# A change to a kernel

A Trainium2 kernel in raw Bass for eight cores. Each change is traced through the code before it is run; then its result is given, and at the end why.

## The inputs

From the reference program:

~~~python
kernel_name = 'mk_conv_preact_d2_conv_nchw2048_r2_bb03f7'
~~~

The reference program's inputs, by name, type and shape, before any split over the cores:

~~~text
x: float32 [4, 1024, 32, 32]
L0_conv_w_hw: float32 [32, 32, 1, 1]
L0_conv_b_hw: float32 [32]
L0_conv_gn_w: float32 [32]
L0_conv_gn_b: float32 [32]
L0_conv_w_b1: float32 [32, 32, 3, 3]
L0_conv_b_b1: float32 [32]
L0_conv_a_b1: float32 [1]
L0_conv_w_b2: float32 [32, 32, 3, 3]
L0_conv_b_b2: float32 [32]
L0_conv_a_b2: float32 [1]
L0_conv_w_cat: float32 [32, 64, 1, 1]
L0_conv_b_cat: float32 [32]
L1_conv_w_hw: float32 [32, 32, 1, 1]
L1_conv_b_hw: float32 [32]
L1_conv_gn_w: float32 [32]
L1_conv_gn_b: float32 [32]
L1_conv_w_b1: float32 [32, 32, 3, 3]
L1_conv_b_b1: float32 [32]
L1_conv_a_b1: float32 [1]
L1_conv_w_b2: float32 [32, 32, 3, 3]
L1_conv_b_b2: float32 [32]
L1_conv_a_b2: float32 [1]
L1_conv_w_cat: float32 [32, 64, 1, 1]
L1_conv_b_cat: float32 [32]
~~~

## The kernel

This version passes the check below. Parts that the changes do not touch are left out, as marked.

~~~python
from contextlib import ExitStack
import numpy as np
import concourse.bass as bass
from concourse import mybir
from concourse.alu_op_type import AluOpType as ALU
ACT = mybir.ActivationFunctionType
F32 = mybir.dt.float32
F16 = mybir.dt.float16
BF16 = mybir.dt.bfloat16
I32 = mybir.dt.int32
AX = mybir.AxisListType
CORES = 8
P = 128
B, CH, H, W = 4, 1024, 32, 32
CG = 32
G = P // CG
NPIX = H * W
TILES = B * CH // P // CORES
EPS = 1e-5
LAYERS = 2
LAST = LAYERS * TILES - 1
GX = 256
SHIFTS = (-1, 0, 1, 3)
PITCH = W + 2
LEAD = 2
SLOTS = H + 1
PADDED = LEAD + SLOTS * PITCH + 2
CONV_BASE = (0, -1)
CONV_DX = ((-1, 0, 1), (-2, 0, 2))
CONV_BLOCKS = ((0, 1, 2, None), (0, None, 1, 2))
HALF = NPIX // 2
HROWS = H // 2
VEC = ("b_hw", "gn_w", "gn_b", "b_b1", "b_b2", "b_cat", "a_b1", "a_b2")
NV = len(VEC)
C_CONV = NV
N_SMALL = C_CONV + 2 * 3 * CG
C_CATN = 0
C_CATT = 2 * P
N_CAT = 4 * P
REPS = 3
HLS = 3
class Inst:
    def __init__(self, n):
        self.n = n
    def __add__(self, d):
        return Inst(self.n + d)
    def __sub__(self, d):
        return Inst(self.n - d)
    @property
    def live(self):
        return 0 <= self.n <= LAST
    @property
    def layer(self):
        return self.n // TILES
    @property
    def parity(self):
        return self.n % 2
    @property
    def tile(self):
        return self.n % TILES
    @property
    def before(self):
        return Inst(self.n - TILES)
    @property
    def after(self):
        return Inst(self.n + TILES)
    def done(self, per=1):
        return (self.n + 1) * per
    @property
    def whole(self):
        return [(self.n + 1, slice(0, NPIX))]
    @property
    def parts(self):
        if self.n < LAST:
            return self.whole
        return [(self.n + 1 + i, slice(i * HALF, (i + 1) * HALF)) for i in range(2)]
def half(stage, i):
    def on_half(n):
        stage(n, n.parts[i:i + 1])
    return on_half
def run_steps(prologue, order, epilogue):
    ahead = set()
    for stage, n in prologue:
        stage(Inst(n))
        ahead.add((stage, n))
    for n in range(LAST):
        for stage, offset in order:
            if Inst(n + offset).live and (stage, n + offset) not in ahead:
                stage(Inst(n + offset))
    for stage, offset in epilogue:
        stage(Inst(LAST + offset))
def build(nc, x_in, par_in, hw_in, cat_in, out):
    with ExitStack() as ctx:
        def sb(name, shape, dt=F32):
            return ctx.enter_context(nc.sbuf_tensor(name, shape, dt))
        def psum(name, shape):
            return ctx.enter_context(nc.psum_tensor(name, shape, F32))
        sems = {}
        def sem(name):
            if name not in sems:
                sems[name] = ctx.enter_context(nc.semaphore(name))
            return sems[name]
# ... lines 103 to 112 left out
        def col(name, la, k=None):
            return single[name][:, la:la + 1] if k is None else pair[name][:, la, k:k + 1]
# ... lines 115 to 119 left out
        ones_all = sb("ones_all", [P, P])
# ... lines 121 to 138 left out
        rep = [sb(f"rep{i}", [P, G, 2, PADDED], F16) for i in range(REPS)]
# ... lines 140 to 153 left out
        SM = {}
        def sm(name, n, width=1):
            if name not in SM:
                SM[name] = (sum(w for _, w in SM.values()), width)
            at, w = SM[name]
            assert at + w <= 48
            return small[:, n.n % 4, at:at + w]
        keep = sb("keep", [P, TILES])
        mt = sb("mt", [P, TILES])
        zps = [psum(f"zps{k}", [P, NPIX]) for k in range(2)]
        wps = psum("wps", [P, NPIX])
        sps = psum("sps", [P, 512])
        hps = psum("hps", [P, 512])
        LARGEST, LARGEST_CAT, SHARES = slice(0, 2 * LAYERS), slice(4, 4 + LAYERS), slice(8, 8 + 2 * LAYERS)
        HW_OUT = slice(0, 2 * H)
        MEAN, VAR, LOGIT, KAPPA = slice(0, 1), slice(4, 5), slice(8, 9), slice(12, 13)
        MOMENTS = slice(VAR.start, VAR.start + 2)
        def weights_bank(n):
            return zps[0] if n.n == LAST else wps
        def sum_of(n):
            return pre[0] if n.n == LAST else wsum
        def share_bank(n):
            return sps if n.n == LAST else hps
        def img(ap):
            return ap.rearrange("p (h w) -> p h w", w=W)
        def need(eng, name, n, per=1):
            if n.live:
                eng.wait_ge(sem(name), n.done(per))
        def sum_x(n):
            return sm("mom", n, 2)[:, 0:1]
        def sum_sq(n):
            return sm("mom", n, 2)[:, 1:2]
        def need_sums(eng, n):
            if n.layer == 0:
                need(eng, "sx", n)
            else:
                need(eng, "xnew", n.before)
        COPIES = [(g, s) for s in range(len(SHIFTS)) for g in range(G)]
        FIRST_BLOCKS = G * (len(SHIFTS) - 1)
        def need_first_blocks(eng, n):
            eng.wait_ge(sem(f"rep{n.n % REPS}"), 16 * (n.n // REPS + 1) * FIRST_BLOCKS)
        def need_last_block(eng, n):
            eng.wait_ge(sem(f"rep_last{n.n % REPS}"), 16 * (n.n // REPS + 1) * G)
        def x_of(n):
            return xin[n.tile] if n.layer == 0 else xmid[n.tile]
        FIRST_HALVES = [(f"load0_{i}", slice(i * HALF, (i + 1) * HALF)) for i in range(2)]
        def need_x(eng, n):
            if n.layer == 0:
                for name in (s for s, _ in FIRST_HALVES) if n.n == 0 else (f"load{n.tile}",):
                    eng.wait_ge(sem(name), 16)
            else:
                need(eng, "xnew", n.before)
        def replicate(eng, n):
            need(eng, "l", n)
            need(eng, "z2", n - REPS)
            eng.wait_ge(sem("pads"), HLS + 2 * REPS)
            src, dst = hl[n.n % HLS], rep[n.n % REPS]
            for g, s in COPIES:
                shift = SHIFTS[s]
                r0 = max(0, shift - 1)
                r1 = min(H, H + shift)
                at = LEAD + (r0 - shift + 1) * PITCH
                size = (r1 - r0) * PITCH
                eng.dma_start(
                    dst[s * CG:(s + 1) * CG, g, :, at:at + size],
                    src[g * CG:(g + 1) * CG, :, r0 * PITCH:r0 * PITCH + size],
                ).then_inc(sem(f"rep_last{n.n % REPS}" if s == len(SHIFTS) - 1 else f"rep{n.n % REPS}"), 16)
        block = ctx.enter_context(nc.Block())
        @block.sync
        def _(sp):
            for half_sem, at in FIRST_HALVES:
                sp.dma_start(xin[0][:, at], x_in[0][:, at]).then_inc(sem(half_sem), 16)
            sp.dma_start(par[:], par_in).then_inc(sem("par"), 16)
            def load(n):
                sp.dma_start(xin[n.tile][:], x_in[n.tile]).then_inc(sem(f"load{n.tile}"), 16)
            def load_hw(n):
                sp.dma_start(w_hw[:], hw_in).then_inc(sem("w_hw"), 16)
            def load_cat(n):
                sp.dma_start(w_cat[:], cat_in).then_inc(sem("w_cat"), 16)
            def replicate_all(n):
                replicate(sp, n)
            def store(n):
                if n.layer == 1:
                    for i, (count, at) in enumerate(n.parts):
                        if n.n == LAST - 1:
                            sp.wait_ge(sem("fin_pool"), 1)
                        else:
                            sp.wait_ge(sem("fin"), count - TILES - (n.n == LAST))
                        sp.dma_start(out[n.tile][:, at], yout[n.tile][:, at]).then_inc(sem(f"store{n.tile}_{i}"), 16)
            run_steps([(load, 1), (load_hw, 0), (load, 2), (load_cat, 0), (load, 3), (replicate_all, 0), (replicate_all, 1)],
                      [(replicate_all, 2), (store, -2)],
                      [(store, -2), (store, -1), (store, 0)])
            for n in range(TILES, LAST + 1):
                for i, _ in enumerate(Inst(n).parts):
                    sp.wait_ge(sem(f"store{n % TILES}_{i}"), 16)
        @block.gpsimd
        def _(pool):
            g = nc.gpsimd
            chain = [0]
            def then(ins):
                chain[0] += 1
                ins.then_inc(sem("setup_pool"), 1)
                pool.wait_ge(sem("setup_pool"), chain[0])
            then(g.memset(ones_blk[:], 0.0))
            for i in range(G):
                at = slice(i * CG, (i + 1) * CG)
                g.memset(ones_blk[at, at], 1.0).then_inc(sem("blocks"), 1)
            pool.wait_ge(sem("blocks"), G)
            g.memset(ones_all[:], 1.0).then_inc(sem("ones_all"), 1)
            g.memset(nums[:, 0:1], -0.5)
            g.memset(nums[:, 1:2], 0.5)
# ... lines 265 to 272 left out
            for i in range(REPS):
                g.memset(rep[i][:, :, :, 0:head], 0.0).then_inc(sem("pads"), 1)
                g.memset(rep[i][:, :, :, tail:PADDED], 0.0).then_inc(sem("pads"), 1)
            def deviation(n):
                need(pool, "veps", n)
                g.tensor_tensor(sm("rs", n, 2), sm("veps", n, 2), nums[:, 0:2], ALU.pow).then_inc(sem("rs"), 1)
                need(pool, "rs", n)
                g.tensor_tensor(sm("nmr", n), sm("negm", n), sm("rs", n, 2)[:, 0:1], ALU.mult).then_inc(sem("nmr"), 1)
            def normalise(n):
                need(pool, "xnew", n - 4)
                need(pool, "wsum", n - 3)
                g.tensor_scalar(gx[n.n % 4][:], x_of(n)[:], sm("negm", n), sm("rs", n, 2)[:, 0:1],
                                ALU.add, ALU.mult).then_inc(sem("gx"), 1)
            def half_scale(n):
                g.tensor_tensor(sm("hr", n), sm("rs", n, 2)[:, 0:1], nums[:, 4:5], ALU.mult).then_inc(sem("hr"), 1)
            def low(n):
                need(pool, "gx", n)
                need(pool, "h", n)
                dst = hl[n.n % HLS][:, :, :].rearrange("p e (h w) -> p e h w", w=PITCH)
                g.tensor_tensor(dst[:, 1, :, 0:W], img(gx[n.n % 4][:]), dst[:, 0, :, 0:W],
                                ALU.subtract).then_inc(sem("l"), 1)
            def scale_blocks(n):
                pool.wait_ge(sem("bases"), 1)
                for la in range(LAYERS):
                    g.tensor_scalar(v12_blk[:, la], ones_blk[:], col("v12", la), 0.0, ALU.mult, ALU.add).then_inc(sem("v12_blk"), 1)
                    g.tensor_scalar(v12_hi[:, la], ones_blk[:], col("v12", la), 0.0, ALU.mult, ALU.add).then_inc(sem("v12_blk"), 1)
            def scale_bases(n):
                for la in range(LAYERS):
                    g.tensor_scalar(v_blk[:, la], ones_blk[:], col("v_base", la), 0.0, ALU.mult, ALU.add).then_inc(sem("v_blk"), 1)
            def gate_columns(n):
                need(pool, "thw", n)
                g.tensor_scalar(colp1[n.n % 4][:], thw[n.n % 4][:, H:2 * H], 1.0, 1.0, ALU.add,
                                ALU.mult).then_inc(sem("colp1"), 1)
                need(pool, "colp1", n)
                need(pool, "gate", n - 2)
                need(pool, "gx", n)
                need(pool, "pre_c", n - 2)
                cols = colp1[n.n % 4][:].unsqueeze(1).broadcast_to([P, H, W])
                g.tensor_tensor(img(gate1[n.parity][:]), img(gx[n.n % 4][:]), cols, ALU.mult).then_inc(sem("gate1"), 1)
            def gate_mean(n):
                need(pool, "gate", n)
                g.tensor_tensor(sm("negmu", n), sm("gsum", n), nums[:, 2:3], ALU.mult).then_inc(sem("negmu"), 1)
            def gate_rstd(n):
                need(pool, "sqg", n)
                g.tensor_tensor(sm("vg", n), sm("gsq", n), nums[:, 3:4], ALU.add).then_inc(sem("vg"), 1)
                need(pool, "vg", n)
                g.tensor_tensor(sm("rg", n), sm("vg", n), nums[:, 0:1], ALU.pow).then_inc(sem("rg"), 1)
                need(pool, "rg", n)
                if n.n == 0:
                    pool.wait_ge(sem("bases"), 1)
                g.tensor_tensor(sm("rwv", n), sm("rg", n), col("gn_w_v", n.layer), ALU.mult).then_inc(sem("rwv"), 1)
                g.tensor_tensor(sm("rw", n), sm("rg", n), col("gn_w_n", n.layer), ALU.mult).then_inc(sem("rw"), 1)
                need(pool, "rw", n)
                need(pool, "negmu", n)
                g.tensor_scalar(sm("shift", n), sm("rw", n), sm("negmu", n), vec["gn_b"][n.layer],
                                ALU.mult, ALU.add).then_inc(sem("shift"), 1)
            def totals(n):
                g.tensor_scalar(sm("cx", n), sm("negm", n), float(NPIX), sum_x(n),
                                ALU.mult, ALU.add).then_inc(sem("cx"), 1)
# ... lines 332 to 336 left out
                else:
                    slot = slice(n.tile, n.tile + 1)
                    pool.wait_ge(sem("keep"), n.tile + 1)
                    g.tensor_scalar(mt[:, slot], keep[:, slot], sm("negm", n), 0.5 / GX,
                                    ALU.subtract, ALU.mult).then_inc(sem("mty"), 1)
# ... lines 342 to 344 left out
                if n.n == 0:
                    pool.wait_ge(sem("weights"), 1)
                scales = pair["scale"][:, n.layer]
                g.tensor_tensor(sm("gs", n, 2), scales, sm("gsumx", n).broadcast_to([P, 2]), ALU.mult).then_inc(sem("gs"), 1)
            def final(n):
                pool.wait_ge(sem("mty"), n.tile + 1)
                need(pool, "xnew", n)
                y = yout[n.tile]
                g.tensor_scalar(y[:], y[:], 0.5 / GX, mt[:, n.tile:n.tile + 1], ALU.mult, ALU.add).then_inc(sem("fin_pool"), 1)
            run_steps([(deviation, 0), (normalise, 0), (half_scale, 0), (deviation, 1), (normalise, 1), (low, 1),
                       (half_scale, 1), (deviation, 2), (half_scale, 2), (normalise, 2), (low, 2), (gate_columns, 0),
                       (gate_columns, 1), (totals, 0), (gate_mean, 0), (scale_blocks, 0), (gate_rstd, 0), (scale_bases, 0)],
                      [(gate_mean, 0), (gate_columns, 1), (deviation, 2), (half_scale, 2), (normalise, 2), (low, 2),
                       (gate_rstd, 0), (totals, 1)],
                      [(gate_mean, 0), (gate_rstd, 0), (final, -1)])
        @block.scalar
        def _(act):
            a = nc.scalar
            act.wait_ge(sem("blocks"), G)
            group_mean = 1.0 / (CG * NPIX)
            for blk, value in ((mean_blk, group_mean), (var_blk, group_mean / GX ** 2), (half_blk, 0.5)):
                a.activation(blk[:], ones_blk[:], ACT.Identity, scale=value).then_inc(sem("scaled_blocks"), 1)
            def softmax_gn_b(n):
                act.wait_ge(sem("negbmax"), 1)
                for la in range(LAYERS):
                    a.activation(col("e11", la), vec["gn_b"][la], ACT.Exp, bias=col("negbmax", la)).then_inc(sem("e11"), 1)
                    a.activation(gnb_e[:, la], gnb_all[:, la], ACT.Exp, bias=col("negbmax", la),
                                 accum_out=col("e11sum", la)).then_inc(sem("e11"), 1)
            def scale_cat(n):
                act.wait_ge(sem("w_cat"), 16)
                act.wait_ge(sem("weights"), 1)
                for la in range(LAYERS):
                    for k in range(2):
                        at = C_CATT + k * P
                        a.activation(cat_t[:, la, k], w_cat[:, la, at:at + P], ACT.Identity,
                                     scale=col("unscale", la, k)).then_inc(sem("cat_t"), 1)
            def square_x(n):
                need_x(act, n)
                need(act, "sqx", n - 1)
# ... lines 384 to 391 left out
                a.activation(junk[0][:], x_of(n)[:], ACT.Square, bias=sm("negm", n),
                             accum_out=sum_sq(n)).then_inc(sem("sqx"), 1)
            def high(n):
                need(act, "nmr", n)
                if (n - HLS).live:
                    need_first_blocks(act, n - HLS)
                    need_last_block(act, n - HLS)
                need(act, "wgx", n - HLS)
                dst = hl[n.n % HLS][:, :, :].rearrange("p e (h w) -> p e h w", w=PITCH)
                a.activation(dst[:, 0, :, 0:W], img(x_of(n)[:]), ACT.Identity, bias=sm("nmr", n),
                             scale=sm("rs", n, 2)[:, 0:1]).then_inc(sem("h"), 1)
            def gate_input(n):
                need(act, "negm", n)
                need(act, "rows", n)
                need(act, "xs", n)
                need(act, "hw", n - 4)
                a.activation(hwin[n.n % 4][:], xs[n.n % 4][:], ACT.Identity, bias=sm("negm", n),
                             scale=1.0 / W).then_inc(sem("hwin"), 1)
            def gates(n):
                need(act, "hw", n)
                need(act, "hr", n)
                if n.n == 0:
                    act.wait_ge(sem("scaled_vec"), 1)
                a.activation(thw[n.n % 4][:], sps[:, HW_OUT], ACT.Tanh, bias=col("half_b_hw", n.layer),
                             scale=sm("hr", n)).then_inc(sem("thw"), 1)
            def square_gate(n):
                need(act, "negmu", n)
                need(act, "sqg", n - 1)
                a.activation(junk[1][:], gate[n.parity][:], ACT.Square, bias=sm("negmu", n),
                             accum_out=sm("gsq", n)).then_inc(sem("sqg"), 1)
            def slope_conv(n, k, parts):
                need(act, f"pre{k + 1}", n - 1)
                la = n.layer
                for count, at in parts:
                    act.wait_ge(sem(f"z{k + 1}"), count)
                    a.activation(slope[k][:, at], zps[k][:, at], ACT.Identity, bias=col("slope_b", la, k),
                                 scale=vec[f"a_b{k + 1}"][la]).then_inc(sem(f"slope{k + 1}"), 1)
            def slope1(n):
                slope_conv(n, 0, n.whole)
            def slope2(n, parts=None):
                slope_conv(n, 1, parts or n.parts)
            def exponent(n):
                need(act, "negmax", n)
                a.activation(sm("e", n), lrep[n.n % 4][:, 0:1], ACT.Exp, bias=sm("negmax", n)).then_inc(sem("exp"), 1)
                a.activation(eall[n.n % 4][:], lall[n.n % 4][:], ACT.Exp, bias=sm("negmax", n),
                             accum_out=sm("esum", n)).then_inc(sem("esum"), 1)
            def constant_terms(n):
                need(act, "rsum", n)
                a.activation(sm("x21", n), sm("e", n), ACT.Identity, scale=sm("rsum", n)).then_inc(sem("x21"), 1)
                need(act, "shift", n)
                need(act, "x21", n)
                a.activation(sm("c", n), sm("x21", n), ACT.Identity, bias=col("k0", n.layer),
                             scale=sm("shift", n)).then_inc(sem("c"), 1)
            def kappa(n):
                need(act, "kappa", n)
                a.activation(sm("kap", n), share_bank(n)[:, KAPPA], ACT.Identity).then_inc(sem("kap"), 1)
            def tanh_weights(n, parts=None):
                need(act, "kap", n)
                for count, at in parts or n.parts:
                    act.wait_ge(sem("w"), count)
                    w = weights_bank(n)[:, at]
                    a.activation(w, w, ACT.Tanh, bias=sm("kap", n),
                                 scale=col("half_tanh", n.layer)).then_inc(sem("tanhw"), 1)
            def final(n, parts=None):
                if n.layer == 1:
                    act.wait_ge(sem("mty"), n.tile + 1)
                    y = yout[n.tile]
                    for count, at in parts or n.parts:
                        act.wait_ge(sem("xnew"), count)
                        a.activation(y[:, at], y[:, at], ACT.Identity, bias=mt[:, n.tile:n.tile + 1], scale=0.5 / GX).then_inc(sem("fin"), 1)
            run_steps([(square_x, 0), (high, 0), (square_x, 1), (high, 1), (square_x, 2), (gate_input, 0), (gates, 0),
                       (softmax_gn_b, 0), (high, 2), (scale_cat, 0), (gate_input, 1), (gates, 1), (gate_input, 2),
                       (square_x, 3), (slope1, 0), (slope2, 0), (square_gate, 0)],
                      [(slope2, -1), (gates, 1), (square_gate, 0), (square_x, 2), (exponent, -1),
                       (slope1, 0), (constant_terms, -1), (final, -2), (high, 2), (kappa, -1), (tanh_weights, -1),
                       (gate_input, 2)],
                      [(slope2, -1), (square_gate, 0), (exponent, -1), (slope1, 0), (constant_terms, -1), (final, -2),
                       (half(slope2, 0), 0), (half(slope2, 1), 0), (exponent, 0), (constant_terms, 0),
                       (kappa, -1), (tanh_weights, -1), (kappa, 0), (half(tanh_weights, 0), 0),
                       (half(tanh_weights, 1), 0), (half(final, 0), 0), (half(final, 1), 0)])
        @block.vector
        def _(dve):
            v = nc.vector
            chain = [0]
            def then(ins):
                chain[0] += 1
                ins.then_inc(sem("setup_dve"), 1)
                dve.wait_ge(sem("setup_dve"), chain[0])
# ... lines 480 to 482 left out
            def vec_of(name):
                return par[:, :, VEC.index(name)]
            def largest_conv(la):
                def stage(n):
                    dve.wait_ge(sem("par"), 16)
                    for k in range(2):
                        at = C_CONV + k * 3 * CG
                        v.tensor_reduce(wmax[:, 2 * la + k:2 * la + k + 1], par[:, la, at:at + 3 * CG], AX.X, ALU.max,
                                        apply_absolute_value=True).then_inc(sem("wmax"), 1)
                return stage
            def largest_cat(n):
                dve.wait_ge(sem("w_cat"), 16)
                for la in range(LAYERS):
                    v.tensor_reduce(wmax[:, 2 * LAYERS + la:2 * LAYERS + la + 1], w_cat[:, la, C_CATN:C_CATN + 2 * P], AX.X,
                                    ALU.max, apply_absolute_value=True).then_inc(sem("wmax_cat"), 1)
            def setup_vectors(n):
                then(v.tensor_copy(gnb_rep[:], vec_of("gn_b").unsqueeze(2).broadcast_to([P, LAYERS, CG])))
                for la in range(LAYERS):
                    ins = v.transpose(gnb_all[:, la], gnb_rep[:, la])
                then(ins)
                v.tensor_reduce(single["negbmax"][:], gnb_all[:], AX.X, ALU.max, negate=True).then_inc(sem("negbmax"), 1)
                v.tensor_scalar(single["half_b_hw"][:], vec_of("b_hw"), 0.5, None, ALU.mult).then_inc(sem("scaled_vec"), 1)
                then(v.tensor_scalar(single["gn_w_n"][:], vec_of("gn_w"), float(NPIX) ** 0.5, None, ALU.mult))
            def power_of_two(bound, largest):
                then(v.tensor_scalar(bound, largest, 2.0 ** -20, None, ALU.max))
                then(v.tensor_scalar(bound.bitcast(I32), bound.bitcast(I32), 0x7F800000, None, ALU.bitwise_and))
            def setup_scales(n):
                dve.wait_ge(sem("largest"), 1)
                power_of_two(p2[:, 0:2 * LAYERS], wps[:, LARGEST])
                p2_conv = p2[:, 0:2 * LAYERS].rearrange("p (l k) -> p l k", k=2)
                v.tensor_scalar(unscale, p2_conv, 2.0 ** -14 / GX, None, ALU.mult)
                then(v.reciprocal(scale, p2_conv))
                then(v.tensor_scalar(scale, scale, 2.0 ** 14, None, ALU.mult))
                v.scalar_tensor_tensor(bias, b_conv, float(GX), scale, ALU.mult, ALU.mult)
            def setup_weights(n):
                for la in range(LAYERS):
                    for k in range(2):
                        at = C_CONV + k * 3 * CG
                        ins = v.tensor_scalar(wscaled[:, la, k, :], par[:, la, at:at + 3 * CG], col("scale", la, k), None,
                                              ALU.mult)
                then(ins)
                v.tensor_tensor(slope_b, bias, alpha, ALU.mult)
                whole = wscaled[:].rearrange("p l k x -> p (l k x)")
                hi, lo = (w[:].rearrange("p l k d o -> p (l k d o)") for w in (whi, wlo))
                then(v.tensor_copy(hi, whole))
                v.tensor_tensor(lo, whole, hi, ALU.subtract).then_inc(sem("weights"), 1)
            def setup_shares(n):
                dve.wait_ge(sem("e11"), 2 * LAYERS)
                then(v.reciprocal(single["x11"][:], single["e11sum"][:]))
                v.tensor_tensor(single["x11"][:], single["x11"][:], single["e11"][:], ALU.mult).then_inc(sem("x11"), 1)
                dve.wait_ge(sem("x11"), 1)
                v.tensor_tensor(single["k0"][:], single["x11"][:], vec_of("b_cat"), ALU.mult)
# ... lines 535 to 558 left out
            def setup_low_blocks(n):
                dve.wait_ge(sem("bases"), 1)
                dve.wait_ge(sem("v12_blk"), 2 * LAYERS)
                v.tensor_tensor(v12_lo[:], v12_blk[:], v12_hi[:], ALU.subtract).then_inc(sem("consts"), 1)
            def row_sums(n):
                if n.n == 0:
                    for i, (name, at) in enumerate(FIRST_HALVES):
                        dve.wait_ge(sem(name), 16)
                        ins = v.tensor_reduce(xs[0][:, i * HROWS:(i + 1) * HROWS], img(xin[0][:, at]), AX.X, ALU.add)
                else:
                    need_x(dve, n)
                    ins = v.tensor_reduce(xs[n.n % 4][:, 0:H], img(x_of(n)[:]), AX.X, ALU.add)
                ins.then_inc(sem("rows"), 1)
                if n.layer == 0:
                    need(dve, "rows", n)
                    v.tensor_reduce(sum_x(n), xs[n.n % 4][:, 0:H], AX.X, ALU.add).then_inc(sem("sx"), 1)
            def column_sums(n):
                v.tensor_reduce(xs[n.n % 4][:, H:2 * H], x_of(n)[:].rearrange("p (h w) -> p w h", w=W), AX.X,
                                ALU.add).then_inc(sem("xs"), 1)
            def pivot(n):
                need_sums(dve, n)
                first = x_of(n)[:, 0:1]
                v.tensor_scalar(sm("twice", n), first, 2.0, None, ALU.mult).then_inc(sem("twice"), 1)
                v.tensor_scalar(sm("around", n), first, -float(NPIX), sum_x(n), ALU.mult,
                                ALU.add).then_inc(sem("around"), 1)
            def mean(n):
                need(dve, "m", n)
                v.tensor_scalar(sm("negm", n), hps[:, MEAN], -1.0, None, ALU.mult).then_inc(sem("negm"), 1)
# ... lines 587 to 611 left out
                                       ALU.add).then_inc(sem("var_x"), 1)
                dve.wait_ge(sem("var_x"), n.tile + 1)
                v.tensor_scalar(sm("veps", n, 2), sm("var", n).broadcast_to([P, 2]), 0.0, 4 * EPS, ALU.max,
                                ALU.add).then_inc(sem("veps"), 1)
            def low(n):
                need(dve, "gx", n)
                need(dve, "h", n)
                dst = hl[n.n % HLS][:, :, :].rearrange("p e (h w) -> p e h w", w=PITCH)
                v.tensor_tensor(dst[:, 1, :, 0:W], img(gx[n.n % 4][:]), dst[:, 0, :, 0:W],
                                ALU.subtract).then_inc(sem("l"), 1)
            def prelu(n, k, parts):
                need(dve, "wsum" if k == 1 else "pre_c", n - 1)
                sums = sm("psum", n, 3)
                for count, at in parts:
                    i = k + count - n.done()
                    dve.wait_ge(sem(f"slope{k + 1}"), count)
                    v.scalar_tensor_tensor(pre[k][:, at], zps[k][:, at], col("bias", n.layer, k), slope[k][:, at],
                                           ALU.add, ALU.max, accum_out=sums[:, i:i + 1]).then_inc(sem(f"pre{k + 1}"), 1)
            def prelu1(n):
                prelu(n, 0, n.whole)
            def prelu2(n, parts=None):
                prelu(n, 1, parts or n.parts)
            def branch_sums(n):
                need(dve, "gs", n)
                need(dve, "pre1", n)
                need(dve, "pre2", n)
                v.tensor_tensor(sm("y", n, 2), sm("psum", n, 3)[:, 0:2], sm("gs", n, 2), ALU.add).then_inc(sem("y"), 1)
            def gate_rows(n):
                need(dve, "gate1", n)
                need(dve, "wsum", n - 2)
                need(dve, "sqg", n - 2)
                rows = thw[n.n % 4][:, 0:H].unsqueeze(2).broadcast_to([P, H, W])
                v.scalar_tensor_tensor(img(gate[n.parity][:]), rows, 1.0, img(gate1[n.parity][:]), ALU.add, ALU.mult,
                                       accum_out=sm("gsum", n)).then_inc(sem("gate"), 1)
            def logits(n):
                need(dve, "mx2", n)
                v.tensor_scalar(lrep[n.n % 4][:], share_bank(n)[:, LOGIT].broadcast_to([P, CG]), 1.0 / NPIX,
                                vec["b_cat"][n.layer], ALU.mult, ALU.add).then_inc(sem("logits"), 1)
                need(dve, "logits", n)
                v.transpose(lall[n.n % 4][:], lrep[n.n % 4][:]).then_inc(sem("lall"), 1)
                need(dve, "lall", n)
                v.tensor_reduce(sm("negmax", n), lall[n.n % 4][:], AX.X, ALU.max, negate=True).then_inc(sem("negmax"), 1)
            def softmax(n):
                need(dve, "esum", n)
                v.reciprocal(sm("rsum", n), sm("esum", n)).then_inc(sem("rsum"), 1)
                need(dve, "rsum", n)
                need(dve, "rwv", n)
                v.tensor_scalar(sm("u", n), sm("rsum", n), sm("rwv", n), sm("e", n), ALU.mult,
                                ALU.mult).then_inc(sem("u"), 1)
            def sum_second(n, parts=None):
                need(dve, "pre1", n)
                for count, at in parts or n.parts:
                    dve.wait_ge(sem("pre2"), count)
                    v.scalar_tensor_tensor(pre[1][:, at], pre[1][:, at], col("ratio", n.layer, 1), pre[0][:, at], ALU.mult,
                                           ALU.add).then_inc(sem("pre_c"), 1)
            def sum_gate(n, parts=None):
                need(dve, "u", n)
                need(dve, "gate", n)
                if n.n < LAST:
                    need(dve, "w", n - 1)
                for count, at in parts or n.parts:
                    dve.wait_ge(sem("pre_c"), count)
                    v.scalar_tensor_tensor(sum_of(n)[:, at], gate[n.parity][:, at], sm("u", n), pre[1][:, at], ALU.mult,
                                           ALU.add).then_inc(sem("wsum"), 1)
            def update(n, parts=None):
                need(dve, "q", n)
                if n.layer == 0:
                    need(dve, "tanhw", n)
                    v.scalar_tensor_tensor(xmid[n.tile][:], wps[:], sm("q", n), gx[n.n % 4][:], ALU.add, ALU.mult,
                                           accum_out=sum_x(n.after)).then_inc(sem("xnew"), 1)
                    return
                for count, at in parts or n.parts:
                    dve.wait_ge(sem("tanhw"), count)
                    v.scalar_tensor_tensor(yout[n.tile][:, at], weights_bank(n)[:, at], sm("q", n), gx[n.n % 4][:, at], ALU.add,
                                           ALU.mult).then_inc(sem("xnew"), 1)
            run_steps([(row_sums, 0), (pivot, 0), (moments, 0), (largest_conv(0), 0), (variance, 0), (largest_conv(1), 0),
                       (row_sums, 1), (pivot, 1), (low, 0), (moments, 1), (setup_scales, 0), (row_sums, 2), (variance, 1),
                       (setup_weights, 0), (mean, 2), (column_sums, 0), (setup_vectors, 0),
                       (variance, 2), (largest_cat, 0), (row_sums, 3), (setup_shares, 0), (column_sums, 1),
                       (column_sums, 2), (mean, 3), (gate_rows, 0), (prelu1, 0),
                       (setup_bases, 0), (variance, 3), (gate_rows, 1), (prelu2, 0), (setup_low_blocks, 0)],
                      [(prelu2, -1), (branch_sums, -1), (sum_second, -1), (logits, -1),
                       (row_sums, 2), (variance, 2), (softmax, -1), (sum_gate, -1), (prelu1, 0),
                       (column_sums, 2), (gate_rows, 1), (update, -1)],
                      [(prelu2, -1), (branch_sums, -1), (sum_second, -1), (logits, -1),
                       (softmax, -1), (sum_gate, -1), (prelu1, 0),
                       (half(prelu2, 0), 0), (branch_sums, 0), (half(prelu2, 1), 0), (half(sum_second, 0), 0),
                       (logits, 0), (half(sum_second, 1), 0), (softmax, 0), (half(sum_gate, 0), 0), (half(sum_gate, 1), 0),
                       (update, -1), (half(update, 0), 0), (half(update, 1), 0)])
        @block.tensor
        def _(pe):
            t = nc.tensor
            def warm_up(bank, times):
                def stage(n):
                    pe.wait_ge(sem("ones_all"), 1)
                    for _ in range(times):
                        t.matmul(bank[:, HALF:HALF + P], ones_all[:], ones_all[:], start=True, stop=True)
                return stage
            def setup_largest(n):
                pe.wait_ge(sem("ones_all"), 1)
                pe.wait_ge(sem("wmax"), 2 * LAYERS)
                t.matmul(wps[:, LARGEST], ones_all[:], wmax[:, 0:2 * LAYERS], start=True, stop=True).then_inc(sem("largest"), 1)
            def setup_shares(n):
                pe.wait_ge(sem("weights"), 1)
                pe.wait_ge(sem("wmax_cat"), LAYERS)
                t.matmul(wps[:, LARGEST_CAT], ones_all[:], wmax[:, 2 * LAYERS:3 * LAYERS], start=True, stop=True)
                pe.wait_ge(sem("x11"), 1)
                for la in range(LAYERS):
                    for k in range(2):
                        at, to = C_CATN + k * P, SHARES.start + 2 * la + k
                        ins = t.matmul(wps[:, to:to + 1], w_cat[:, la, at:at + P], col("x11", la), start=True, stop=True)
                ins.then_inc(sem("v12"), 1)
            def conv_part(n, k, half, d):
                la = n.layer
                if half == 0 and d == 0:
# ... lines 727 to 730 left out
                    if n.n == 0:
                        pe.wait_ge(sem("weights"), 1)
                    need(pe, f"pre{k + 1}", n - 1)
                row0 = CONV_BASE[k] + 1 + half * HROWS
# ... lines 735 to 746 left out
            PARTS = [(k, half, d) for k in range(2) for half in range(2) for d in range(3)]
            def conv(first, last):
                def stage(n):
                    for part in PARTS[first:last]:
                        conv_part(n, *part)
                return stage
            def mean_x2(n):
                need(pe, "y", n)
                if n.n == LAST:
# ... lines 756 to 767 left out
                ins.then_inc(sem("mx2"), 1)
            def mean_x(n):
                need_sums(pe, n)
                if n.n == 0:
                    pe.wait_ge(sem("scaled_blocks"), 2)
                need(pe, "veps", n - 1)
                t.matmul(hps[:, MEAN], mean_blk[:], sum_x(n), start=True, stop=True).then_inc(sem("m"), 1)
            def var_x(n):
                need(pe, "ssq" if n.n < 2 else "sqx", n)
                if n.layer == 0:
                    need(pe, "negm", n)
                    t.matmul(hps[:, VAR], var_blk[:], sum_sq(n), start=True, stop=True).then_inc(sem("var"), 1)
                    return
                need_sums(pe, n)
                need(pe, "logits", n - 3)
                t.matmul(hps[:, MOMENTS], var_blk[:], sm("mom", n, 2), start=True, stop=True).then_inc(sem("var"), 1)
            def hw_gates(n):
                need(pe, "hwin", n)
                need(pe, "thw", n - 1)
                if n.n == 0:
                    pe.wait_ge(sem("w_hw"), 16)
                t.matmul(sps[:, HW_OUT], w_hw[:, n.layer], hwin[n.n % 4][:],
                         start=True, stop=True).then_inc(sem("hw"), 1)
            def constants(n):
                if n.n == 0:
                    pe.wait_ge(sem("scaled_blocks"), 3)
                need(pe, "c", n)
                need(pe, "logits", n)
                need(pe, "veps", n + 3 if (n + 3).live else Inst(LAST))
                t.matmul(share_bank(n)[:, KAPPA], half_blk[:], sm("c", n), start=True, stop=True).then_inc(sem("kappa"), 1)
            def weights_gx(n):
                if n.n == 0:
                    pe.wait_ge(sem("consts"), 1)
# ... lines 801 to 808 left out
                ins.then_inc(sem("wgx"), 1)
            def weights(n, parts=None):
                if n.n == 0:
                    pe.wait_ge(sem("v_blk"), LAYERS)
                for count, part in parts or n.parts:
                    pe.wait_ge(sem("wsum"), count)
                    for at in (slice(0, HALF), slice(HALF, NPIX)) if part == slice(0, NPIX) else (part,):
                        ins = t.matmul(weights_bank(n)[:, at], v_blk[:, n.layer], sum_of(n)[:, at], start=False, stop=True)
                    ins.then_inc(sem("w"), 1)
            first, second, third, fourth, fifth = conv(0, 2), conv(2, 4), conv(4, 6), conv(6, 8), conv(8, 12)
            run_steps([(mean_x, 0), (var_x, 0), (setup_largest, 0), (mean_x, 1), (warm_up(zps[1], 8), 0), (var_x, 1),
                       (warm_up(zps[1], 5), 0), (mean_x, 2), (warm_up(zps[1], 12), 0), (var_x, 2),
                       (warm_up(zps[1], 3), 0), (hw_gates, 0), (warm_up(zps[1], 16), 0), (first, 0),
                       (second, 0), (mean_x, 3), (hw_gates, 1), (third, 0), (fourth, 0), (setup_shares, 0), (var_x, 3),
                       (fifth, 0),
                       (warm_up(wps, 4), 0)],
                      [(first, 0), (hw_gates, 1), (second, 0), (mean_x2, -1), (third, 0),
                       (var_x, 2), (weights_gx, -1), (fourth, 0), (constants, -1), (weights, -1),
                       (fifth, 0)],
                      [(conv(0, 6), 0), (mean_x2, -1), (conv(6, 12), 0), (weights_gx, -1), (mean_x2, 0),
                       (constants, -1), (weights, -1), (weights_gx, 0), (constants, 0),
                       (half(weights, 0), 0), (half(weights, 1), 0)])
def pack(w_hw, b_hw, gn_w, gn_b, w_b1, b_b1, a_b1, w_b2, b_b2, a_b2, w_cat, b_cat):
    small, hw, cat = (np.zeros((P, size), np.float32) for size in (N_SMALL, P, N_CAT))
    for i, a in enumerate((b_hw, gn_w, gn_b, b_b1, b_b2, b_cat)):
        small[:, i] = np.tile(a, G)
    small[:, 6], small[:, 7] = a_b1[0], a_b2[0]
    for k, w in enumerate((w_b1, w_b2)):
        taps = w.transpose(2, 1, 3, 0)
        for s, row in enumerate(CONV_BLOCKS[k]):
            if row is not None:
                at = C_CONV + k * 3 * CG
                small[s * CG:(s + 1) * CG, at:at + 3 * CG] = taps[row].reshape(CG, 3 * CG)
    for g in range(G):
        rows = slice(g * CG, (g + 1) * CG)
        def put(into, at, m):
            into[rows, at + g * CG:at + (g + 1) * CG] = m
        put(hw, 0, w_hw[:, :, 0, 0].T)
        for k in range(2):
            half = w_cat[:, k * CG:(k + 1) * CG, 0, 0]
            put(cat, C_CATN + k * P, half)
            put(cat, C_CATT + k * P, half.T)
    return small, hw, cat
NAMES = ("w_hw", "b_hw", "gn_w", "gn_b", "w_b1", "b_b1", "a_b1", "w_b2", "b_b2", "a_b2", "w_cat", "b_cat")
def kernel(**inputs):
# ... lines 854 to 859 left out
    x_in = nc.dram_tensor("x_in", x.shape[1:], F32, kind="ExternalInput").ap()
    given = [nc.dram_tensor(name, a.shape, F32, kind="ExternalInput").ap() for name, a in params.items()]
    out = nc.dram_tensor("out", x.shape[1:], F32, kind="ExternalOutput").ap()
# ... lines 863 to 867 left out
~~~

## The check

Each version is built for the chip and then run in the instruction-level simulator with its race detector on. The run must end, and the outputs must be finite and agree with the reference within bounds. A version can fail by a data race, a semaphore race, a deadlock, NaN or inf, wrong values, a read of memory that it has not written, or a refusal by the build. The simulator fills memory that was never written with NaN and refuses most reads of bytes that still belong to an earlier tile.

## Change 1, to the kernel above

~~~diff
--- before.py
+++ after.py
@@ -189,9 +189,21 @@
             else:
                 need(eng, "xnew", n.before)
         COPIES = [(g, s) for s in range(len(SHIFTS)) for g in range(G)]
+        FIRST_ON_SP = [(0, 0), (1, 0), (2, 0), (3, 0), (0, 1), (1, 1), (0, 3), (1, 3)]
+        FIRST_ON_ACT = [(0, 2), (1, 2), (2, 2), (3, 2), (2, 1), (3, 1)]
+        LAST_ON_ACT = [(2, 3), (3, 3)]
+        PACED = [(2, 0), (3, 0), (0, 1)]
         FIRST_BLOCKS = G * (len(SHIFTS) - 1)
+        def copied(n, g, s):
+            if n.n == 0 and (g, s) in PACED:
+                return sem(f"paced{PACED.index((g, s))}")
+            return sem(f"rep_last{n.n % REPS}" if s == len(SHIFTS) - 1 else f"rep{n.n % REPS}")
         def need_first_blocks(eng, n):
-            eng.wait_ge(sem(f"rep{n.n % REPS}"), 16 * (n.n // REPS + 1) * FIRST_BLOCKS)
+            if n.n == 0:
+                for i in range(len(PACED)):
+                    eng.wait_ge(sem(f"paced{i}"), 16)
+            on_others = len(PACED) if n.n % REPS == 0 else 0
+            eng.wait_ge(sem(f"rep{n.n % REPS}"), 16 * ((n.n // REPS + 1) * FIRST_BLOCKS - on_others))
         def need_last_block(eng, n):
             eng.wait_ge(sem(f"rep_last{n.n % REPS}"), 16 * (n.n // REPS + 1) * G)
         def x_of(n):
@@ -203,12 +215,12 @@
                     eng.wait_ge(sem(name), 16)
             else:
                 need(eng, "xnew", n.before)
-        def replicate(eng, n):
+        def replicate(eng, n, copies=None):
             need(eng, "l", n)
             need(eng, "z2", n - REPS)
             eng.wait_ge(sem("pads"), HLS + 2 * REPS)
             src, dst = hl[n.n % HLS], rep[n.n % REPS]
-            for g, s in COPIES:
+            for g, s in copies or COPIES:
                 shift = SHIFTS[s]
                 r0 = max(0, shift - 1)
                 r1 = min(H, H + shift)
@@ -217,7 +229,7 @@
                 eng.dma_start(
                     dst[s * CG:(s + 1) * CG, g, :, at:at + size],
                     src[g * CG:(g + 1) * CG, :, r0 * PITCH:r0 * PITCH + size],
-                ).then_inc(sem(f"rep_last{n.n % REPS}" if s == len(SHIFTS) - 1 else f"rep{n.n % REPS}"), 16)
+                ).then_inc(copied(n, g, s), 16)
         block = ctx.enter_context(nc.Block())
         @block.sync
         def _(sp):
@@ -231,7 +243,7 @@
             def load_cat(n):
                 sp.dma_start(w_cat[:], cat_in).then_inc(sem("w_cat"), 16)
             def replicate_all(n):
-                replicate(sp, n)
+                replicate(sp, n, FIRST_ON_SP if n.n == 0 else COPIES)
             def store(n):
                 if n.layer == 1:
                     for i, (count, at) in enumerate(n.parts):
@@ -240,7 +252,7 @@
                         else:
                             sp.wait_ge(sem("fin"), count - TILES - (n.n == LAST))
                         sp.dma_start(out[n.tile][:, at], yout[n.tile][:, at]).then_inc(sem(f"store{n.tile}_{i}"), 16)
-            run_steps([(load, 1), (load_hw, 0), (load, 2), (load_cat, 0), (load, 3), (replicate_all, 0), (replicate_all, 1)],
+            run_steps([(load, 1), (load_hw, 0), (load, 2), (load_cat, 0), (replicate_all, 0), (load, 3), (replicate_all, 1)],
                       [(replicate_all, 2), (store, -2)],
                       [(store, -2), (store, -1), (store, 0)])
             for n in range(TILES, LAST + 1):
@@ -306,7 +318,7 @@
                 need(pool, "colp1", n)
                 need(pool, "gate", n - 2)
                 need(pool, "gx", n)
-                need(pool, "pre_c", n - 2)
+                need(pool, "pre_c", n - 1)
                 cols = colp1[n.n % 4][:].unsqueeze(1).broadcast_to([P, H, W])
                 g.tensor_tensor(img(gate1[n.parity][:]), img(gx[n.n % 4][:]), cols, ALU.mult).then_inc(sem("gate1"), 1)
             def gate_mean(n):
@@ -352,11 +364,12 @@
                 y = yout[n.tile]
                 g.tensor_scalar(y[:], y[:], 0.5 / GX, mt[:, n.tile:n.tile + 1], ALU.mult, ALU.add).then_inc(sem("fin_pool"), 1)
             run_steps([(deviation, 0), (normalise, 0), (half_scale, 0), (deviation, 1), (normalise, 1), (low, 1),
-                       (half_scale, 1), (deviation, 2), (half_scale, 2), (normalise, 2), (low, 2), (gate_columns, 0),
-                       (gate_columns, 1), (totals, 0), (gate_mean, 0), (scale_blocks, 0), (gate_rstd, 0), (scale_bases, 0)],
-                      [(gate_mean, 0), (gate_columns, 1), (deviation, 2), (half_scale, 2), (normalise, 2), (low, 2),
-                       (gate_rstd, 0), (totals, 1)],
-                      [(gate_mean, 0), (gate_rstd, 0), (final, -1)])
+                       (half_scale, 1), (gate_columns, 0), (totals, 0), (deviation, 2), (half_scale, 2), (normalise, 2),
+                       (low, 2), (gate_mean, 0), (scale_blocks, 0), (gate_rstd, 0), (scale_bases, 0)],
+                      [(gate_mean, -1), (gate_rstd, -1), (gate_columns, 0), (deviation, 2), (half_scale, 2), (normalise, 2),
+                       (low, 2), (totals, 0)],
+                      [(gate_mean, -1), (gate_rstd, -1), (gate_columns, 0), (totals, 0), (gate_mean, 0), (gate_rstd, 0),
+                       (final, -1)])
         @block.scalar
         def _(act):
             a = nc.scalar
@@ -426,6 +439,10 @@
                     act.wait_ge(sem(f"z{k + 1}"), count)
                     a.activation(slope[k][:, at], zps[k][:, at], ACT.Identity, bias=col("slope_b", la, k),
                                  scale=vec[f"a_b{k + 1}"][la]).then_inc(sem(f"slope{k + 1}"), 1)
+            def replicate_first(n):
+                replicate(act, n, FIRST_ON_ACT)
+            def replicate_last(n):
+                replicate(act, n, LAST_ON_ACT)
             def slope1(n):
                 slope_conv(n, 0, n.whole)
             def slope2(n, parts=None):
@@ -459,15 +476,16 @@
                     for count, at in parts or n.parts:
                         act.wait_ge(sem("xnew"), count)
                         a.activation(y[:, at], y[:, at], ACT.Identity, bias=mt[:, n.tile:n.tile + 1], scale=0.5 / GX).then_inc(sem("fin"), 1)
-            run_steps([(square_x, 0), (high, 0), (square_x, 1), (high, 1), (square_x, 2), (gate_input, 0), (gates, 0),
-                       (softmax_gn_b, 0), (high, 2), (scale_cat, 0), (gate_input, 1), (gates, 1), (gate_input, 2),
-                       (square_x, 3), (slope1, 0), (slope2, 0), (square_gate, 0)],
-                      [(slope2, -1), (gates, 1), (square_gate, 0), (square_x, 2), (exponent, -1),
+            run_steps([(square_x, 0), (high, 0), (square_x, 1), (replicate_first, 0), (high, 1), (replicate_last, 0),
+                       (gate_input, 0), (gates, 0), (softmax_gn_b, 0), (scale_cat, 0), (square_x, 2), (slope1, 0),
+                       (high, 2), (square_x, 3), (slope2, 0), (gate_input, 1), (square_gate, 0), (gates, 1),
+                       (exponent, 0)],
+                      [(slope2, -1), (square_gate, -1), (gates, 0), (square_x, 2), (exponent, -1),
                        (slope1, 0), (constant_terms, -1), (final, -2), (high, 2), (kappa, -1), (tanh_weights, -1),
-                       (gate_input, 2)],
-                      [(slope2, -1), (square_gate, 0), (exponent, -1), (slope1, 0), (constant_terms, -1), (final, -2),
-                       (half(slope2, 0), 0), (half(slope2, 1), 0), (exponent, 0), (constant_terms, 0),
-                       (kappa, -1), (tanh_weights, -1), (kappa, 0), (half(tanh_weights, 0), 0),
+                       (gate_input, 1)],
+                      [(slope2, -1), (square_gate, -1), (gates, 0), (exponent, -1), (slope1, 0), (constant_terms, -1),
+                       (final, -2), (square_gate, 0), (half(slope2, 0), 0), (half(slope2, 1), 0), (exponent, 0),
+                       (constant_terms, 0), (kappa, -1), (tanh_weights, -1), (kappa, 0), (half(tanh_weights, 0), 0),
                        (half(tanh_weights, 1), 0), (half(final, 0), 0), (half(final, 1), 0)])
         @block.vector
         def _(dve):
@@ -685,16 +703,16 @@
                     v.scalar_tensor_tensor(yout[n.tile][:, at], weights_bank(n)[:, at], sm("q", n), gx[n.n % 4][:, at], ALU.add,
                                            ALU.mult).then_inc(sem("xnew"), 1)
             run_steps([(row_sums, 0), (pivot, 0), (moments, 0), (largest_conv(0), 0), (variance, 0), (largest_conv(1), 0),
-                       (row_sums, 1), (pivot, 1), (low, 0), (moments, 1), (setup_scales, 0), (row_sums, 2), (variance, 1),
-                       (setup_weights, 0), (mean, 2), (column_sums, 0), (setup_vectors, 0),
-                       (variance, 2), (largest_cat, 0), (row_sums, 3), (setup_shares, 0), (column_sums, 1),
-                       (column_sums, 2), (mean, 3), (gate_rows, 0), (prelu1, 0),
-                       (setup_bases, 0), (variance, 3), (gate_rows, 1), (prelu2, 0), (setup_low_blocks, 0)],
+                       (row_sums, 1), (pivot, 1), (low, 0), (moments, 1), (setup_scales, 0), (variance, 1),
+                       (setup_weights, 0), (column_sums, 0), (setup_vectors, 0), (row_sums, 2), (largest_cat, 0), (mean, 2),
+                       (setup_shares, 0), (row_sums, 3), (variance, 2), (gate_rows, 0), (prelu1, 0), (mean, 3),
+                       (setup_bases, 0), (column_sums, 1), (prelu2, 0), (variance, 3), (branch_sums, 0),
+                       (sum_second, 0), (setup_low_blocks, 0)],
                       [(prelu2, -1), (branch_sums, -1), (sum_second, -1), (logits, -1),
                        (row_sums, 2), (variance, 2), (softmax, -1), (sum_gate, -1), (prelu1, 0),
-                       (column_sums, 2), (gate_rows, 1), (update, -1)],
+                       (column_sums, 1), (gate_rows, 0), (update, -1)],
                       [(prelu2, -1), (branch_sums, -1), (sum_second, -1), (logits, -1),
-                       (softmax, -1), (sum_gate, -1), (prelu1, 0),
+                       (softmax, -1), (sum_gate, -1), (prelu1, 0), (gate_rows, 0),
                        (half(prelu2, 0), 0), (branch_sums, 0), (half(prelu2, 1), 0), (half(sum_second, 0), 0),
                        (logits, 0), (half(sum_second, 1), 0), (softmax, 0), (half(sum_gate, 0), 0), (half(sum_gate, 1), 0),
                        (update, -1), (half(update, 0), 0), (half(update, 1), 0)])
@@ -706,6 +724,13 @@
                     pe.wait_ge(sem("ones_all"), 1)
                     for _ in range(times):
                         t.matmul(bank[:, HALF:HALF + P], ones_all[:], ones_all[:], start=True, stop=True)
+                return stage
+            def warm_with_copies(bank, times):
+                def stage(n):
+                    for i in range(len(PACED)):
+                        pe.wait_ge(sem(f"paced{i}"), 16)
+                        for _ in range(times):
+                            t.matmul(bank[:, HALF:HALF + P], ones_all[:], ones_all[:], start=True, stop=True)
                 return stage
             def setup_largest(n):
                 pe.wait_ge(sem("ones_all"), 1)
@@ -817,16 +842,14 @@
                     ins.then_inc(sem("w"), 1)
             first, second, third, fourth, fifth = conv(0, 2), conv(2, 4), conv(4, 6), conv(6, 8), conv(8, 12)
             run_steps([(mean_x, 0), (var_x, 0), (setup_largest, 0), (mean_x, 1), (warm_up(zps[1], 8), 0), (var_x, 1),
-                       (warm_up(zps[1], 5), 0), (mean_x, 2), (warm_up(zps[1], 12), 0), (var_x, 2),
-                       (warm_up(zps[1], 3), 0), (hw_gates, 0), (warm_up(zps[1], 16), 0), (first, 0),
-                       (second, 0), (mean_x, 3), (hw_gates, 1), (third, 0), (fourth, 0), (setup_shares, 0), (var_x, 3),
-                       (fifth, 0),
-                       (warm_up(wps, 4), 0)],
-                      [(first, 0), (hw_gates, 1), (second, 0), (mean_x2, -1), (third, 0),
+                       (warm_up(zps[1], 26), 0), (hw_gates, 0), (warm_with_copies(zps[1], 3), 0), (first, 0),
+                       (second, 0), (mean_x, 2), (third, 0), (var_x, 2), (fourth, 0), (setup_shares, 0), (mean_x, 3),
+                       (fifth, 0), (var_x, 3), (first, 1), (second, 1), (hw_gates, 1), (mean_x2, 0)],
+                      [(first, 0), (hw_gates, 0), (second, 0), (mean_x2, -1), (third, 0),
                        (var_x, 2), (weights_gx, -1), (fourth, 0), (constants, -1), (weights, -1),
                        (fifth, 0)],
-                      [(conv(0, 6), 0), (mean_x2, -1), (conv(6, 12), 0), (weights_gx, -1), (mean_x2, 0),
-                       (constants, -1), (weights, -1), (weights_gx, 0), (constants, 0),
+                      [(conv(0, 2), 0), (hw_gates, 0), (conv(2, 6), 0), (mean_x2, -1), (conv(6, 12), 0), (weights_gx, -1),
+                       (mean_x2, 0), (constants, -1), (weights, -1), (weights_gx, 0), (constants, 0),
                        (half(weights, 0), 0), (half(weights, 1), 0)])
 def pack(w_hw, b_hw, gn_w, gn_b, w_b1, b_b1, a_b1, w_b2, b_b2, a_b2, w_cat, b_cat):
     small, hw, cat = (np.zeros((P, size), np.float32) for size in (N_SMALL, P, N_CAT))
~~~

### Trace

1. Hunks in order.
 - Copy tables, `copied`, `need_first_blocks`: semaphores `paced0..2` and the `rep0` threshold.
 - `replicate` takes a list. SP issues 8 copies for n=0, and `load 3` moves behind them.
 - `gate_columns` waits `pre_c` of n-1. Pool runs `gate_columns`, `gate_mean`, `gate_rstd` and `totals` one step later.
 - ACT issues 8 copies for n=0. `gates`, `gate_input` and `square_gate` shift, and `exponent 0` enters the prologue.
 - DVE: `column_sums` and `gate_rows` shift; `branch_sums 0` and `sum_second 0` enter the prologue.
 - PE: `warm_with_copies` on `zps[1]`; `first 1`, `second 1`, `mean_x2 0` enter the prologue; `hw_gates` shifts; banks `hps`, `sps`, `zps[0]`.

2. Are all 16 copies of tile 0 made once? SP has (0..3,0), (0,1), (1,1), (0,3), (1,3); ACT has (0..3,2), (2,1), (3,1), then (2,3), (3,3). That is 8+6+2, without repetition. Destinations differ in partition block or in g, so queues do not overlap.

3. Semaphore counts. For n=0, shifts 0..2 give 12 copies, 3 of them on `paced`, so `rep0` reaches 9*16=144; the wait is 16*(12-3)=144. For n=3 it is 16*(24-3)=336=144+192, and for n=6 it is 528. `rep_last0` gets 64, the full total. Can copies of n=3 help the wait for 144? `replicate(3)` needs `l`>=4, which needs `h`>=4, and `high(3)` waits for tile 0's copies. It also needs `z2`>=1. Each wait is for a full total, as the Trainium skill's DMA page demands (only the full count says that the data landed). Closed.

4. `l` comes from DVE (tile 0) and Pool (the rest). Can `low(1)` meet `l`>=1 first? On ACT `high(1)` follows `replicate_first`, which waits `l`>=1, and `low(1)` needs `h`>=2. So it cannot. The ACT copies read `hl[0]` after `l` and write `rep[0]` after `pads`>=9. SBUF-to-SBUF DMA from ACT is a plain HWDGE copy and legal.

5. Prologue, tested for a cycle. PE up to `warm_up 26` needs tiles 0 and 1 statistics, all before DVE's `variance 1`. `hw_gates 0` needs `hwin` 1: ACT passes `high 1` (`nmr` 2 from Pool after `variance 1`) and needs `xs` 1, from DVE `column_sums 0`. The paced copies need `l` 1 and `pads` 9. `load 3` follows SP's copies, also behind `l` 1; its readers come later.

6. DVE `mean 2` waits `m`>=3 from PE `mean_x 2`, after `second 0`. That needs `veps` 2, `sx` 3 (`row_sums 2`, earlier on DVE) and the convolution inputs: available. ACT `square_x 2` then gives `sqx` 3. PE runs `third 0`, `var_x 2`; DVE reaches `variance 2` after `setup_shares` (`e11` 4 from ACT, already issued) and `row_sums 3`. PE `setup_shares` needs `x11`, made by then.

7. DVE `gate_rows 0` needs `gate1`: Pool `gate_columns 0` now comes before `deviation 2`, with `thw` 1 from ACT `gates 0`. `prelu1 0` needs `slope1` 1, placed before `high 2`. `mean 3` needs PE `mean_x 3`. `prelu2 0` needs ACT past `high 2` (`nmr` 3, after `variance 2`) and `square_x 3` (after `mean 3`), plus `z2` from `fifth`. `variance 3` needs `var_x 3` behind `fifth`. `branch_sums 0` needs `gs` 1 from `totals 0`, before `deviation 2` on Pool. `setup_low_blocks` needs `v12_blk` 4: Pool gets there through `low 2` (`h` 3) and `gate_mean 0`. No cycle.

8. End of prologues. PE `first 1` needs `rep1` and `pre1`>=1; `hw_gates 1` needs `hwin` 2, from ACT after `slope2 0`; `mean_x2 0` needs `y` 1. ACT `exponent 0` waits `negmax` 1 from DVE `logits 0`, which runs in loop trip 1 and needs only `mx2` 1. Trip 0 is empty on PE, DVE and ACT through `ahead` or liveness. On Pool all of trip 0 is also ahead or not live.

9. Middle trip n=2. ACT: `slope2 1`, `square_gate 1` (`negmu` 2 ← Pool trip 2 ← `gate` 2 ← DVE end of trip 1), `gates 2`, `square_x 4` (`xnew` 1 ← DVE trip 1). Pool must first leave trip 1: `low 3` needs `high 3` in ACT trip 1, which needs `wgx` 1 from PE trip 1. `gate_columns 2` needs `pre_c` 2 from DVE's `sum_second 1`; `branch_sums 1` before it needs `gs` 2, from `totals 1` at Pool's trip 1. `softmax 1` needs `rwv` 2, behind `sqg` 2. These run forward without a loop.

10. PSUM banks. Does `mean_x2 0` write `hps` while `variance 3` reads it? `y` 1 comes from `branch_sums 0`, which follows `variance 3` on DVE. `mean_x 2` and `mean_x 3` wait `veps` 2 and 3; `var_x` waits `negm`. `first 1` overwrites `zps[0]` only after `pre1` 1, and `prelu1 0` itself waited `slope1` 1. `constants 0` waits `logits` 1 and `veps` 4. `hw_gates` waits the previous `thw`. At the end, `mean_x2(7)` may use `sps` while `gates(7)` reads it: `y` 8 needs `pre2` 7+1, hence a `slope2` half that follows `gates 7` on ACT, a strict FIFO queue. Closed.

11. Slots reused. `totals(n)` now reads `sum_x(n)` later, and `update(n)` writes `sum_x(n+4)` into the same slot through `accum_out`. `branch_sums(n)` waits `gs` of `totals(n)`, issued after `cx`, and precedes `update(n)` on DVE. `negm(n+4)` is written in trip n+2, after `branch_sums(n)` in trip n+1. `thw[n%4]` is rewritten by `gates(n)` after `slope2(n-1)`, whose `z2` needed `pre2` of n-2, later on DVE than `gate_rows(n-4)`. `xs` row slots: `row_sums(n+2)` follows `prelu2(n-1)`, so ACT is beyond `gate_input(n-2)`. `gate1` keeps `gate` n-2, and `pre_c` n-1 is stronger than n-2.

12. Does `sum_second 0`, now ahead of the `bases` wait on DVE, read `ratio` safely? The line that writes it is omitted. Every earlier DVE setup result lies behind `pre2` 1, an increment on a later DVE instruction, which `sum_second` waits for. Same-queue stale reads, the danger that the Trainium skill's VectorE page describes, are excluded by that wait if `ratio` is written in a DVE setup stage.

13. Last trip. Pool: `gate_columns 7` (`pre_c` 7), `totals 7`, `gate_mean 7`, `gate_rstd 7`. ACT `gates 7` needs `hw` 8, after `conv(0,2)` on PE; `slope1 7` lets DVE do `prelu1 7`, `gate_rows 7`; then `square_gate 7` and the halves proceed. `fin` counts remain 1, 2, 3, 4. Each offset covers tiles to 7 once: `gate_input 7` in trip 6, `gate_rows 7` in the epilogue.

14. Omitted waits in `conv_part`, `mean_x2`, `square_x`, `totals`, `setup_bases` and `weights_gx` cannot be checked. The riskiest new access is the early `mean_x2 0` in `hps`, closed by `need(pe, "y", n)` with `branch_sums 0` behind `variance 3`. No printed line gives a fault. The forecast is a pass, with the residue in a hidden wait that the new order could turn into a cycle.

Verdict before the run: it passes the check (chance of passing: 82 in 100).

### Result

The version passed the check.

## Why change 1 passed

A near version failed with a semaphore race:

~~~text
SemaphoreRace: PE (I-1413) waits for semaphore $109 rep0 >= 144, which can be met by SP (I-61) (incremented it to 16), Activation (I-556) (incremented it to 32), SP (I-62) (incremented it to 48), Activation (I-557) (incremented it to 64), SP (I-63) (incremented it to 80), Activation (I-558) (incremented it to 96), SP (I-64) (incremented it to 112), Activation (I-559) (incremented it to 128), SP (I-65) (incremented it to 144) and also by Activation (I-557) (incremented it to 64), SP (I-63) (incremented it to 80), Activation (I-558) (incremented it to 96), SP (I-64) (incremented it to 112), Activation (I-559) (incremented it to 128), SP (I-65) (incremented it to 144), Activation (I-560) (incre [cut]
~~~

From that version to this one:

~~~diff
--- before.py
+++ after.py
@@ -193,7 +193,16 @@
         FIRST_ON_ACT = [(0, 2), (1, 2), (2, 2), (3, 2), (2, 1), (3, 1)]
         LAST_ON_ACT = [(2, 3), (3, 3)]
+        PACED = [(2, 0), (3, 0), (0, 1)]
         FIRST_BLOCKS = G * (len(SHIFTS) - 1)
+        def copied(n, g, s):
+            if n.n == 0 and (g, s) in PACED:
+                return sem(f"paced{PACED.index((g, s))}")
+            return sem(f"rep_last{n.n % REPS}" if s == len(SHIFTS) - 1 else f"rep{n.n % REPS}")
         def need_first_blocks(eng, n):
-            eng.wait_ge(sem(f"rep{n.n % REPS}"), 16 * (n.n // REPS + 1) * FIRST_BLOCKS)
+            if n.n == 0:
+                for i in range(len(PACED)):
+                    eng.wait_ge(sem(f"paced{i}"), 16)
+            on_others = len(PACED) if n.n % REPS == 0 else 0
+            eng.wait_ge(sem(f"rep{n.n % REPS}"), 16 * ((n.n // REPS + 1) * FIRST_BLOCKS - on_others))
         def need_last_block(eng, n):
             eng.wait_ge(sem(f"rep_last{n.n % REPS}"), 16 * (n.n // REPS + 1) * G)
@@ -221,5 +230,5 @@
                     dst[s * CG:(s + 1) * CG, g, :, at:at + size],
                     src[g * CG:(g + 1) * CG, :, r0 * PITCH:r0 * PITCH + size],
-                ).then_inc(sem(f"rep_last{n.n % REPS}" if s == len(SHIFTS) - 1 else f"rep{n.n % REPS}"), 16)
+                ).then_inc(copied(n, g, s), 16)
         block = ctx.enter_context(nc.Block())
         @block.sync
@@ -717,8 +726,8 @@
                         t.matmul(bank[:, HALF:HALF + P], ones_all[:], ones_all[:], start=True, stop=True)
                 return stage
-            def warm_with_copies(bank, copies, times):
+            def warm_with_copies(bank, times):
                 def stage(n):
-                    for count in copies:
-                        pe.wait_ge(sem("rep0"), 16 * count)
+                    for i in range(len(PACED)):
+                        pe.wait_ge(sem(f"paced{i}"), 16)
                         for _ in range(times):
                             t.matmul(bank[:, HALF:HALF + P], ones_all[:], ones_all[:], start=True, stop=True)
@@ -834,5 +843,5 @@
             first, second, third, fourth, fifth = conv(0, 2), conv(2, 4), conv(4, 6), conv(6, 8), conv(8, 12)
             run_steps([(mean_x, 0), (var_x, 0), (setup_largest, 0), (mean_x, 1), (warm_up(zps[1], 8), 0), (var_x, 1),
-                       (warm_up(zps[1], 26), 0), (hw_gates, 0), (warm_with_copies(zps[1], (9, 10, 11), 3), 0), (first, 0),
+                       (warm_up(zps[1], 26), 0), (hw_gates, 0), (warm_with_copies(zps[1], 3), 0), (first, 0),
                        (second, 0), (mean_x, 2), (third, 0), (var_x, 2), (fourth, 0), (setup_shares, 0), (mean_x, 3),
                        (fifth, 0), (var_x, 3), (first, 1), (second, 1), (hw_gates, 1), (mean_x2, 0)],
~~~

The change splits tile 0's copies between the SP and ACT queues and lets PE warm up in step with them. The easiest place to break was a PE wait on a partial count of `rep0`. The near version had `pe.wait_ge(sem("rep0"), 16 * count)` for 9, 10 and 11. Its message shows why that fails: `rep0 >= 144` was reachable by five SP and four Activation increments, and also by another mix that reaches Activation (I-560). Twelve copies from two queues fed one semaphore, so 144 did not say which nine had landed.

This version gives (2,0), (3,0) and (0,1) their own semaphores through `copied`, and `warm_with_copies` waits for each at 16, its only increment. The nine remaining first-block copies make `rep0` exactly 16*9 = 144. `on_others` subtracts three for n=0, 3 and 6, so the later thresholds are 336 and 528. The number 144 is in both versions: before it was a subset of 192, now it is every increment issued until tile 3. Tile 3's copies are held back by `need(eng, "l", n)`, since `high(3)` waits for tile 0's copies.

The rule comes from the message; the Trainium skill's DMA page agrees that only the full count says that the data landed.

On a chip. No chip run of this version is shown, and a pass in the simulator leaves that open.

The trace in hindsight. The forecast was right. Step 3 decided it: 144 is the full total on `rep0` and each paced semaphore gets one 16. Step 12 rested on left-out `ratio` lines and step 14 on left-out waits; the pass settles both for the simulator only.

To carry over. When copies feeding one semaphore are split over two issuing queues, check that every increment that a wait on it does not count is ordered after the wait or after the increments that the wait counts; a copy that must be seen before others not so ordered needs a semaphore that those others do not raise.
